# Startup loads merged and moved between queues, the softmax divisor product moved to GpSimd, and the prologue order of the engines rearranged

A Trainium2 kernel in raw Bass, reviewed for correctness before it was run.

## The reference

~~~python
import numpy as np
import jax
import jax.numpy as jnp
def _softmax(x, axis=-1):
    return jax.nn.softmax(x, axis=axis)
def _gelu(x):
    return jax.nn.gelu(x, approximate=True)
def _silu(x):
    return jax.nn.silu(x)
def _sigmoid(x):
    return jax.nn.sigmoid(x)
def _layernorm(x, axis=-1, eps=1e-05):
    m = jnp.mean(x, axis=axis, keepdims=True)
    v = jnp.var(x, axis=axis, keepdims=True)
    return (x - m) / jnp.sqrt(v + eps)
def _scatter_add(tgt, idx, src, axis=0):
    return tgt.at[idx].add(src)
def _segment_sum(src, seg, n):
    return jax.ops.segment_sum(src, seg, n)
kernel_name = 'mk_cond_resid_d2_seqx_r2_655991'
def setup_inputs(seed: int=0):
    np.random.seed(seed)
    _w = jnp.asarray
    def _rec_inputs():
        import jax
        import jax.numpy as jnp
        _rk = jax.random.key(seed)
        x = -0.0003929 + 0.9999 * jax.random.normal(jax.random.fold_in(_rk, 1), (64, 128, 512), jnp.float32)
        _lenS = 128 - jax.random.randint(jax.random.fold_in(_rk, 7), (64,), 0, max(1, 128 // 4) + 1, jnp.int32)
        _lenS2 = 128 - jax.random.randint(jax.random.fold_in(_rk, 8), (64,), 0, max(1, 128 // 4) + 1, jnp.int32)
        itok_B_0_2 = jax.random.randint(jax.random.fold_in(_rk, 11), (64,), 0, 3, jnp.int32)
        itok_B_0_63 = jax.random.randint(jax.random.fold_in(_rk, 12), (64,), 0, 64, jnp.int32)
        return (x, itok_B_0_2, itok_B_0_63)
    x, itok_B_0_2, itok_B_0_63 = _rec_inputs()
    def _L0_cond_setup():
        import jax, jax.numpy as jnp
        import numpy as np
        NEG_INF = -1e+30
        key = jax.random.key(seed)
        k1, k2, k3, k4, k5 = jax.random.split(key, 5)
        B, S, D, A = (16, 512, 512, 128)
        hidden = jax.random.normal(k1, (B, S, D), dtype=jnp.float32)
        W1 = jax.random.normal(k2, (D, A), dtype=jnp.float32) / np.sqrt(D)
        b1 = jax.random.normal(k3, (A,), dtype=jnp.float32) * 0.01
        v = jax.random.normal(k4, (A,), dtype=jnp.float32) / np.sqrt(A)
        prompt_type_ids = jax.random.randint(k5, (B,), 0, 3, dtype=jnp.int32)
        return {'hidden': hidden, 'W1': W1, 'b1': b1, 'v': v, 'prompt_type_ids': prompt_type_ids}
    _L0_cond_all = _L0_cond_setup()
    _L0_cond_in = {k: v for k, v in _L0_cond_all.items() if k in ('W1', 'b1', 'v')}
    del _L0_cond_all
    def _L1_cond_setup():
        import jax, jax.numpy as jnp
        import numpy as np
        NUM_CATEGORIES = 64
        INPUT_DIM = 512
        HIDDEN_DIM = 512
        B = 128
        S = 64
        key = jax.random.key(seed)
        kx, kc, kw = jax.random.split(key, 3)
        x = jax.random.normal(kx, (B, S, INPUT_DIM), dtype=jnp.float32)
        cat_ids = jax.random.randint(kc, (B,), 0, NUM_CATEGORIES, dtype=jnp.int32)
        W = 0.02 * jax.random.normal(kw, (NUM_CATEGORIES, INPUT_DIM, HIDDEN_DIM), dtype=jnp.float32)
        b = jnp.zeros((NUM_CATEGORIES, HIDDEN_DIM), dtype=jnp.float32)
        return {'x': x, 'cat_ids': cat_ids, 'W': W, 'b': b}
    _L1_cond_all = _L1_cond_setup()
    _L1_cond_in = {k: v for k, v in _L1_cond_all.items() if k in ('W', 'b')}
    del _L1_cond_all
    return {'x': x, 'itok_B_0_2': itok_B_0_2, 'itok_B_0_63': itok_B_0_63, 'L0_cond_W1': _L0_cond_in['W1'], 'L0_cond_b1': _L0_cond_in['b1'], 'L0_cond_v': _L0_cond_in['v'], 'L1_cond_W': _L1_cond_in['W'], 'L1_cond_b': _L1_cond_in['b']}
def reference(x, itok_B_0_2, itok_B_0_63, L0_cond_W1, L0_cond_b1, L0_cond_v, L1_cond_W, L1_cond_b):
    import jax
    import jax.numpy as jnp
    def _L0_cond_ref(hidden, W1, b1, v, prompt_type_ids):
        import jax, jax.numpy as jnp
        import numpy as np
        NEG_INF = -1e+30
        B, S, D = hidden.shape
        attn_in = jnp.tanh(jnp.einsum('bsd,da->bsa', hidden, W1) + b1)
        scores = jnp.einsum('bsa,a->bs', attn_in, v)
        idx = jnp.arange(S)
        j = idx[:, None]
        l = idx[None, :]
        prefix_m = l <= j
        postfix_m = l >= j
        cloze_m = l != j
        pt = prompt_type_ids[:, None, None]
        mask = jnp.where(pt == 0, prefix_m[None], jnp.where(pt == 1, postfix_m[None], cloze_m[None]))
        masked_scores = jnp.where(mask, scores[:, None, :], NEG_INF)
        p = jax.nn.softmax(masked_scores, axis=-1)
        cnt = jnp.sum(mask, axis=-1).astype(hidden.dtype)
        pooled = jnp.einsum('bjl,bld->bjd', p, hidden) / cnt[..., None]
        return pooled
    def _L1_cond_ref(x, cat_ids, W, b):
        import jax, jax.numpy as jnp
        import numpy as np
        NUM_CATEGORIES = 64
        INPUT_DIM = 512
        HIDDEN_DIM = 512
        B = 128
        S = 64
        selected_W = W[cat_ids]
        selected_b = b[cat_ids]
        out = jnp.einsum('bsd,bdh->bsh', x, selected_W) + selected_b[:, None, :]
        return out
    x = x + _L0_cond_ref(x, L0_cond_W1, L0_cond_b1, L0_cond_v, itok_B_0_2)
    x = x + _L1_cond_ref(x, itok_B_0_63, L1_cond_W, L1_cond_b)
    return x
_drawn_inputs = setup_inputs
def setup_inputs(seed=0):
    import zlib
    import numpy as np
    out = dict(_drawn_inputs(seed))
    spreads = {'L1_cond_b': (0.0, 0.1)}
    factors = {'L0_cond_W1': 4.115, 'L0_cond_b1': 8.0, 'L0_cond_v': 3.449}
    for name, (base, spread) in spreads.items():
        noise = np.random.default_rng([zlib.crc32(name.encode()), seed]).standard_normal(out[name].shape)
        drawn = base * np.exp(spread * noise) if base else spread * noise
        out[name] = jnp.asarray(drawn.astype(out[name].dtype))
    for name, factor in factors.items():
        out[name] = (out[name] * factor).astype(out[name].dtype)
    return out
~~~

## The kernel before

This version passed the check below.

~~~python
from contextlib import ExitStack
import concourse.bass as bass
from concourse import mybir
ALU = mybir.AluOpType
ACT = mybir.ActivationFunctionType
AXIS_X = mybir.AxisListType.X
F32 = mybir.dt.float32
F32R = mybir.dt.float32r
BF16 = mybir.dt.bfloat16
I32 = mybir.dt.int32
MASKED = -1e30
def program(nc, xg, ids, w1, w, bias, out):
    GROUPS, P, DC, GS = xg.shape
    A = w1.shape[1] // DC
    C = w.shape[0]
    D = w.shape[3]
    S = P
    G = GS // S
    B = GROUPS * G
    assert A == P and w1.shape[1] == DC * A + 2 and D == DC * P and C == P // 2
    HALF = DC // 2
    NX, NT, NW, NH, NL, NZ, NO, NY = 3, 2, 5, 4, 3, 3, 4, 5
    RAW = G
    ctx = ExitStack()
    with ctx:
        def sb(name, shape, dt):
            return ctx.enter_context(nc.sbuf_tensor(name, shape, dt))
        def bank(name):
            return ctx.enter_context(nc.psum_tensor(name, [P, 512], F32))
        def sem(name):
            return ctx.enter_context(nc.semaphore(name))
        x_raw = [sb(f"x_raw{i}", [P, DC, GS], F32) for i in range(NX)]
        xT_hi = [sb(f"xT_hi{i}", [P, DC, GS], F32R) for i in range(NT)]
        xT_lo = [sb(f"xT_lo{i}", [P, DC, GS], F32R) for i in range(NT)]
        w_raw = [sb(f"w_raw{i}", [P, DC, D], F32) for i in range(NW)]
        w_hi = [sb(f"w_hi{i}", [P, DC, D], F32R) for i in range(NH)]
        w_lo = [sb(f"w_lo{i}", [P, DC, D], F32R) for i in range(NL)]
        z_hi = [sb(f"z_hi{i}", [P, D], F32R) for i in range(NZ)]
        z_lo = [sb(f"z_lo{i}", [P, D], F32R) for i in range(NZ)]
        out_sb = [sb(f"out_sb{i}", [P, D], F32) for i in range(NO)]
        attn = sb("attn", [P, GS], F32)
        av_hi = sb("av_hi", [P, GS], F32R)
        av_lo = sb("av_lo", [P, GS], F32R)
        probs = sb("probs", [P, G, S], F32)
        mix_hi = [sb(f"mix_hi{i}", [P, G, S], F32R) for i in range(2)]
        mix_lo = [sb(f"mix_lo{i}", [P, G, S], F32R) for i in range(2)]
        neg_max = sb("neg_max", [P, G], F32)
        row_sum = sb("row_sum", [P, G], F32)
        row_div = sb("row_div", [P, G], F32)
        row_scale = sb("row_scale", [P, G], F32)
        w1_pack = sb("w1_pack", [P, DC * A + 2], F32)
        w1_raw = w1_pack[:, 0:DC * A].rearrange("p (c a) -> p c a", c=DC)
        b1_col = w1_pack[:, DC * A:DC * A + 1]
        v_col = w1_pack[:, DC * A + 1:DC * A + 2]
        w1_hi = sb("w1_hi", [P, DC, A], F32R)
        w1_lo = sb("w1_lo", [P, DC, A], F32R)
        ident = sb("ident", [P, P], F32)
        ident_bf = sb("ident_bf", [P, P], BF16)
        penalty = sb("penalty", [P, 3, S], BF16)
        ones = sb("ones", [P, P], F32R)
        warm = sb("warm", [P, 256], BF16)
        b_raw = sb("b_raw", [P, D], F32)
        b_both = sb("b_both", [P, D], F32R)
        ids_row = sb("ids_row", [1, 2 * B], I32)
        ids_f = sb("ids_f", [1, 2 * B], F32)
        ids_all = sb("ids_all", [P, 2 * B], F32)
        cat_all = ids_all[:, 0:B]
        type_all = ids_all[:, B:2 * B]
        is_prefix = sb("is_prefix", [P, B], F32)
        is_postfix = sb("is_postfix", [P, B], F32)
        row_prefix = sb("row_prefix", [1, B], F32)
        row_postfix = sb("row_postfix", [1, B], F32)
        type_row = sb("type_row", [1, B], I32)
        cat_high = sb("cat_high", [P, B], F32)
        one_hot = sb("one_hot", [P, B], F32R)
        row_i = sb("row_i", [P, 3], I32)
        row_f = sb("row_f", [P, 3], F32)
        seen = sb("seen", [P, B], F32)
        table = sb("table", [P, 1], F32)
        ps_y = [bank(f"ps_y{i}") for i in range(NY)]
        ps_pre = bank("ps_pre")
        ps_scores = bank("ps_scores")
        ps_pT = bank("ps_pT")
        ids_in = sem("ids_in")
        w1_in = sem("w1_in")
        ids_f_ready = sem("ids_f_ready")
        ids_spread = sem("ids_spread")
        ids_ready = sem("ids_ready")
        b_low_in = sem("b_low_in")
        b_high_in = sem("b_high_in")
        x0_in = [sem(f"x0_in{h}") for h in range(2)]
        w0_in = [sem(f"w0_in{h}") for h in range(2)]
        x_in = [sem(f"x_in{i}") for i in range(NX)]
        w_in = [sem(f"w_in{i}") for i in range(NW)]
        out_stored = [sem(f"out_stored{i}") for i in range(NO)]
        pool_step = sem("pool_step")
        consts_ready = sem("consts_ready")
        warm_ready = sem("warm_ready")
        ones_ready = sem("ones_ready")
        setup_step = sem("setup_step")
        kinds_step = sem("kinds_step")
        kinds_ready = sem("kinds_ready")
        row_f_ready = sem("row_f_ready")
        seen_ready = sem("seen_ready")
        w1_hi_ready = sem("w1_hi_ready")
        w1_lo_ready = sem("w1_lo_ready")
        b_hi_ready = sem("b_hi_ready")
        bias_ready = sem("bias_ready")
        wi_ready = sem("wi_ready")
        w_hi_ready = sem("w_hi_ready")
        w_lo_ready = sem("w_lo_ready")
        xT_hi_ready = sem("xT_hi_ready")
        xT_lo_ready = sem("xT_lo_ready")
        pre_done = sem("pre_done")
        attn_ready = sem("attn_ready")
        av_hi_ready = sem("av_hi_ready")
        av_lo_ready = sem("av_lo_ready")
        scores_done = sem("scores_done")
        neg_max_ready = sem("neg_max_ready")
        exp_ready = sem("exp_ready")
        div_ready = sem("div_ready")
        scale_ready = sem("scale_ready")
        probs_ready = sem("probs_ready")
        probsT_done = sem("probsT_done")
        mix_hi_ready = sem("mix_hi_ready")
        mix_lo_ready = sem("mix_lo_ready")
        xw_done = sem("xw_done")
        z_hi_ready = sem("z_hi_ready")
        z_lo_ready = sem("z_lo_ready")
        pz_done = sem("pz_done")
        out_ready = sem("out_ready")
        block = ctx.enter_context(nc.Block())
        halves = [slice(h * HALF, (h + 1) * HALF) for h in range(2)]
        def w_count(k):
            return k - RAW + 1
        def wi_count(k):
            return k + 2
        @block.sync
        def _(sp):
            def load_w(k):
                cat = sp.value_load(ids_row[0:1, k:k + 1], min_val=0, max_val=C - 1)
                if k - NW >= RAW:
                    sp.wait_ge(w_lo_ready, w_count(k - NW))
                elif k >= NW:
                    sp.wait_ge(xw_done, k - NW + 1)
                sp.dma_start(w_raw[k % NW][:], w[bass.ds(cat, 1)].rearrange("a p c h -> p (a c) h"))\
                    .then_inc(w_in[k % NW], 16)
            def load_x(g):
                if g == NX:
                    sp.wait_ge(xw_done, RAW)
                elif g > NX:
                    sp.wait_ge(xT_lo_ready, g - NX)
                    sp.wait_ge(pre_done, g - NX + 1)
                sp.dma_start(x_raw[g % NX][:], xg[g]).then_inc(x_in[g % NX], 16)
            def store(k):
                sp.wait_ge(out_ready, k + 1)
                sp.dma_start(out[k], out_sb[k % NO][:]).then_inc(out_stored[k % NO], 16)
            sp.dma_start(ids_row[:], ids.rearrange("(a n) -> a n", a=1)).then_inc(ids_in, 16)
            sp.dma_start(x_raw[0][:, halves[0], :], xg[0][:, halves[0], :]).then_inc(x0_in[0], 16)
            sp.wait_ge(ids_in, 16)
            cat_0 = sp.value_load(ids_row[0:1, 0:1], min_val=0, max_val=C - 1)
            for h, c in enumerate(halves):
                sp.dma_start(w_raw[0][:, c, :], w[bass.ds(cat_0, 1), :, c, :].rearrange("a p c h -> p (a c) h"))\
                    .then_inc(w0_in[h], 16)
            load_w(1)
            load_w(2)
            load_x(1)
            load_w(3)
            load_w(4)
            load_w(5)
            load_x(2)
            load_w(6)
            for t in range(B + 3):
                g, b = t // G, t % G
                if t >= 3:
                    store(t - 3)
                if b == 3 and g + 3 < GROUPS:
                    load_x(g + 3)
                if t + 2 + NW < B:
                    load_w(t + 2 + NW)
            for slot in range(NO):
                sp.wait_ge(out_stored[slot], 16 * (B // NO + (1 if slot < B % NO else 0)))
        @block.gpsimd
        def _(pool):
            nc.gpsimd.memset(ident[:], 0.0).then_inc(pool_step, 1)
            nc.gpsimd.memset(ident_bf[:], 0.0).then_inc(pool_step, 1)
            nc.gpsimd.memset(penalty[:], 0.0).then_inc(pool_step, 1)
            pool.wait_ge(pool_step, 3)
            nc.gpsimd.affine_select(out=ident[:], in_=ident[:], compare_op=ALU.not_equal, fill=1.0, base=0,
                                    pattern=[[-1, P]], channel_multiplier=1).then_inc(consts_ready, 1)
            nc.gpsimd.affine_select(out=ident_bf[:], in_=ident_bf[:], compare_op=ALU.not_equal, fill=1.0,
                                    base=0, pattern=[[-1, P]], channel_multiplier=1).then_inc(consts_ready, 1)
            nc.gpsimd.affine_select(out=penalty[:, 0, :], in_=penalty[:, 0, :], compare_op=ALU.is_ge,
                                    fill=MASKED, base=0, pattern=[[-1, S]], channel_multiplier=1)\
                .then_inc(consts_ready, 1)
            nc.gpsimd.affine_select(out=penalty[:, 1, :], in_=penalty[:, 1, :], compare_op=ALU.is_ge,
                                    fill=MASKED, base=0, pattern=[[1, S]], channel_multiplier=-1)\
                .then_inc(consts_ready, 1)
            nc.gpsimd.affine_select(out=penalty[:, 2, :], in_=penalty[:, 2, :], compare_op=ALU.not_equal,
                                    fill=MASKED, base=0, pattern=[[-1, S]], channel_multiplier=1)\
                .then_inc(consts_ready, 1)
            nc.gpsimd.iota(row_i[:, 0:1], pattern=[[0, 1]], base=2 - S, channel_multiplier=1)\
                .then_inc(consts_ready, 1)
            nc.gpsimd.iota(row_i[:, 1:2], pattern=[[0, 1]], base=1, channel_multiplier=-1)\
                .then_inc(consts_ready, 1)
            nc.gpsimd.iota(row_i[:, 2:3], pattern=[[0, 1]], base=0, channel_multiplier=1)\
                .then_inc(consts_ready, 1)
            pool.wait_ge(w_in[2], 16)
            pool.dma_start(b_raw[0:C, :], bias).then_inc(b_low_in, 16)
            pool.dma_start(b_raw[C:P, :], bias).then_inc(b_high_in, 16)
        @block.scalar
        def _(act):
            def split_xT_hi(g):
                act.wait_ge(x_in[g % NX], 16 * (g // NX + (1 if g % NX else 0)))
                if g > NT:
                    act.wait_ge(xw_done, G * (g - NT + 1))
                nc.scalar.activation(xT_hi[g % NT][:], x_raw[g % NX][:], ACT.Copy).then_inc(xT_hi_ready, 1)
            def split_w_hi(k):
                act.wait_ge(wi_ready, wi_count(k))
                if k - NH >= RAW:
                    act.wait_ge(xw_done, k - NH + 1)
                nc.scalar.activation(w_hi[k % NH][:], w_raw[k % NW][:], ACT.Copy).then_inc(w_hi_ready, 1)
            def tanh_group(g):
                act.wait_ge(pre_done, g + 1)
                if g >= 1:
                    act.wait_ge(scores_done, g)
                nc.scalar.activation(attn[:], ps_pre[:], ACT.Tanh, bias=b1_col).then_inc(attn_ready, 1)
                act.wait_ge(attn_ready, g + 1)
                nc.scalar.activation(av_hi[:], attn[:], ACT.Copy, scale=v_col).then_inc(av_hi_ready, 1)
            def exp_group(g):
                act.wait_ge(neg_max_ready, g + 1)
                if g >= 1:
                    act.wait_ge(probsT_done, g)
                for i in range(G):
                    last = nc.scalar.activation(probs[:, i, :], ps_scores[:, i * S:(i + 1) * S], ACT.Exp,
                                                bias=neg_max[:, i:i + 1], accum_out=row_sum[:, i:i + 1])
                last.then_inc(exp_ready, 1)
            def scale_group(g):
                act.wait_ge(scale_ready, g + 1)
                for i in range(G):
                    last = nc.scalar.activation(probs[:, i, :], probs[:, i, :], ACT.Copy, scale=row_scale[:, i:i + 1])
                last.then_inc(probs_ready, 1)
            def split_mix_hi(g):
                act.wait_ge(probsT_done, g + 1)
                if g >= 2:
                    act.wait_ge(pz_done, G * (g - 1))
                nc.scalar.activation(mix_hi[g % 2][:], ps_pT[:].rearrange("p (b j) -> p b j", b=G), ACT.Copy)\
                    .then_inc(mix_hi_ready, 1)
            def split_z_hi(k):
                act.wait_ge(xw_done, k + 1)
                if k >= NZ:
                    act.wait_ge(pz_done, k - NZ + 1)
                nc.scalar.activation(z_hi[k % NZ][:], ps_y[k % NY][:], ACT.Copy).then_inc(z_hi_ready, 1)
            def copy_out(k):
                act.wait_ge(pz_done, k + 1)
                if k >= NO:
                    act.wait_ge(out_stored[k % NO], 16 * (k // NO))
                nc.scalar.activation(out_sb[k % NO][:], ps_y[k % NY][:], ACT.Copy).then_inc(out_ready, 1)
            act.dma_start(w1_pack[:], w1).then_inc(w1_in, 16)
            act.dma_start(x_raw[0][:, halves[1], :], xg[0][:, halves[1], :]).then_inc(x0_in[1], 16)
            act.wait_ge(warm_ready, 1)
            nc.scalar.activation(table[:], warm[:, 0:1], ACT.Tanh)
            act.wait_ge(w1_in, 16)
            nc.scalar.activation(w1_hi[:], w1_raw, ACT.Copy).then_inc(w1_hi_ready, 1)
            tanh_group(0)
            split_z_hi(0)
            exp_group(0)
            scale_group(0)
            split_z_hi(1)
            split_xT_hi(1)
            split_z_hi(2)
            split_mix_hi(0)
            act.wait_ge(b_low_in, 16)
            act.wait_ge(b_high_in, 16)
            nc.scalar.activation(b_both[:], b_raw[:], ACT.Copy).then_inc(b_hi_ready, 1)
            tanh_group(1)
            split_w_hi(4)
            split_z_hi(3)
            split_w_hi(5)
            exp_group(1)
            copy_out(0)
            scale_group(1)
            copy_out(1)
            split_xT_hi(2)
            split_w_hi(6)
            split_w_hi(7)
            for k in range(G + 1, B + 3):
                g, b = k // G, k % G
                if k <= B:
                    split_z_hi(k - 1)
                if b == 0 and g < GROUPS:
                    scale_group(g)
                if b == 1 and g < GROUPS:
                    split_mix_hi(g)
                if b == 2 and g + 1 < GROUPS:
                    tanh_group(g + 1)
                if b == 3 and g + 1 < GROUPS:
                    exp_group(g + 1)
                copy_out(k - 3)
                if b == 0 and g + 1 < GROUPS:
                    split_xT_hi(g + 1)
                if k + 3 < B:
                    split_w_hi(k + 3)
        @block.vector
        def _(dve):
            eye = ident[:].rearrange("p (a j) -> p a j", a=1)
            def diagonal(slot):
                return w_raw[slot][:].rearrange("p c (i j) -> p (c i) j", j=P)[:, ::DC + 1, :]
            def add_identity_0(h):
                dve.wait_ge(w0_in[h], 16)
                blocks = diagonal(0)[:, h * HALF:(h + 1) * HALF, :]
                nc.vector.tensor_tensor(blocks, blocks, eye.to_broadcast([P, HALF, P]), ALU.add).then_inc(wi_ready, 1)
            def add_identity(k):
                dve.wait_ge(w_in[k % NW], 16 * (k // NW + (1 if k % NW else 0)))
                nc.vector.tensor_tensor(diagonal(k % NW), diagonal(k % NW), eye.to_broadcast([P, DC, P]), ALU.add)\
                    .then_inc(wi_ready, 1)
            def split_xT_lo(g):
                dve.wait_ge(xT_hi_ready, g)
                nc.vector.tensor_tensor(xT_lo[g % NT][:], x_raw[g % NX][:], xT_hi[g % NT][:].bitcast(F32),
                                        ALU.subtract).then_inc(xT_lo_ready, 1)
            def split_w_lo(k):
                dve.wait_ge(w_hi_ready, w_count(k))
                if k - NL >= RAW:
                    dve.wait_ge(xw_done, k - NL + 1)
                nc.vector.tensor_tensor(w_lo[k % NL][:], w_raw[k % NW][:], w_hi[k % NH][:].bitcast(F32),
                                        ALU.subtract).then_inc(w_lo_ready, 1)
            def split_av_lo(g):
                dve.wait_ge(av_hi_ready, g + 1)
                nc.vector.scalar_tensor_tensor(av_lo[:], attn[:], v_col, av_hi[:].bitcast(F32),
                                               ALU.mult, ALU.subtract).then_inc(av_lo_ready, 1)
            def max_group(g):
                dve.wait_ge(scores_done, g + 1)
                nc.vector.tensor_reduce(neg_max[:], ps_scores[:].rearrange("p (b l) -> p b l", b=G),
                                        AXIS_X, ALU.max, negate=True).then_inc(neg_max_ready, 1)
            def row_scale_group(g):
                dve.wait_ge(exp_ready, g + 1)
                nc.vector.tensor_tensor(row_div[:], row_sum[:], seen[:, G * g:G * (g + 1)], ALU.mult)\
                    .then_inc(div_ready, 1)
                dve.wait_ge(div_ready, g + 1)
                nc.vector.reciprocal(row_scale[:], row_div[:]).then_inc(scale_ready, 1)
            def split_mix_lo(g):
                dve.wait_ge(mix_hi_ready, g + 1)
                nc.vector.tensor_tensor(mix_lo[g % 2][:], ps_pT[:].rearrange("p (b j) -> p b j", b=G),
                                        mix_hi[g % 2][:].bitcast(F32), ALU.subtract).then_inc(mix_lo_ready, 1)
            def split_z_lo(k):
                dve.wait_ge(z_hi_ready, k + 1)
                nc.vector.tensor_tensor(z_lo[k % NZ][:], ps_y[k % NY][:], z_hi[k % NZ][:].bitcast(F32),
                                        ALU.subtract).then_inc(z_lo_ready, 1)
            nc.vector.memset(warm[:], 0.0).then_inc(warm_ready, 1)
            nc.vector.memset(ones[:].bitcast(F32), 1.0).then_inc(ones_ready, 1)
            dve.wait_ge(ids_in, 16)
            nc.vector.tensor_copy(ids_f[:], ids_row[:]).then_inc(ids_f_ready, 1)
            dve.wait_ge(ids_f_ready, 1)
            nc.vector.tensor_scalar(row_prefix[:], ids_f[:, B:2 * B], 0.0, -2.0, ALU.is_equal, ALU.mult)\
                .then_inc(kinds_step, 1)
            nc.vector.tensor_scalar(row_postfix[:], ids_f[:, B:2 * B], 1.0, -1.0, ALU.is_equal, ALU.mult)\
                .then_inc(kinds_step, 1)
            dve.wait_ge(kinds_step, 2)
            nc.vector.scalar_tensor_tensor(type_row[:], row_prefix[:], 2.0, row_postfix[:], ALU.add, ALU.add)\
                .then_inc(kinds_ready, 1)
            dve.wait_ge(ids_spread, 1)
            nc.vector.tensor_copy(ids_all[:], ps_pT[:, 0:2 * B]).then_inc(ids_ready, 1)
            dve.wait_ge(consts_ready, 8)
            nc.vector.tensor_copy(row_f[:], row_i[:]).then_inc(row_f_ready, 1)
            dve.wait_ge(ids_ready, 1)
            nc.vector.tensor_scalar(is_prefix[:], type_all, 0.0, None, ALU.is_equal).then_inc(setup_step, 1)
            nc.vector.tensor_scalar(is_postfix[:], type_all, 1.0, None, ALU.is_equal).then_inc(setup_step, 1)
            dve.wait_ge(w1_hi_ready, 1)
            nc.vector.tensor_tensor(w1_lo[:], w1_raw, w1_hi[:].bitcast(F32), ALU.subtract)\
                .then_inc(w1_lo_ready, 1)
            dve.wait_ge(row_f_ready, 1)
            dve.wait_ge(setup_step, 2)
            nc.vector.tensor_scalar(is_prefix[:], is_prefix[:], row_f[:, 0:1], float(S - 1), ALU.mult, ALU.add)\
                .then_inc(setup_step, 1)
            add_identity_0(0)
            add_identity_0(1)
            dve.wait_ge(setup_step, 3)
            nc.vector.scalar_tensor_tensor(seen[:], is_postfix[:], row_f[:, 1:2], is_prefix[:],
                                           ALU.mult, ALU.add).then_inc(seen_ready, 1)
            nc.vector.tensor_scalar(cat_high[:], cat_all, float(C), row_f[:, 2:3], ALU.add, ALU.is_equal)\
                .then_inc(setup_step, 1)
            split_av_lo(0)
            dve.wait_ge(setup_step, 4)
            nc.vector.scalar_tensor_tensor(one_hot[:], cat_all, row_f[:, 2:3], cat_high[:],
                                           ALU.is_equal, ALU.add).then_inc(bias_ready, 1)
            add_identity(1)
            max_group(0)
            add_identity(2)
            dve.wait_ge(seen_ready, 1)
            row_scale_group(0)
            split_z_lo(0)
            split_z_lo(1)
            split_xT_lo(1)
            add_identity(3)
            split_mix_lo(0)
            add_identity(4)
            dve.wait_ge(b_hi_ready, 1)
            nc.vector.tensor_tensor(b_both[C:P, :], b_raw[C:P, :], b_both[C:P, :].bitcast(F32), ALU.subtract)\
                .then_inc(bias_ready, 1)
            split_av_lo(1)
            add_identity(5)
            split_w_lo(4)
            max_group(1)
            split_z_lo(2)
            split_z_lo(3)
            row_scale_group(1)
            split_w_lo(5)
            add_identity(6)
            add_identity(7)
            split_xT_lo(2)
            split_w_lo(6)
            split_mix_lo(1)
            split_z_lo(4)
            add_identity(8)
            split_w_lo(7)
            add_identity(9)
            for k in range(G + 2, B + 1):
                g, b = k // G, k % G
                if b == 3 and g + 1 < GROUPS:
                    max_group(g + 1)
                if b == 1 and g + 1 < GROUPS:
                    split_xT_lo(g + 1)
                if k + 2 < B:
                    split_w_lo(k + 2)
                if b == 1 and g < GROUPS:
                    split_mix_lo(g)
                if b == 2 and g + 1 < GROUPS:
                    split_av_lo(g + 1)
                split_z_lo(k - 1)
                if k + 4 < B:
                    add_identity(k + 4)
                if b == 3 and g + 1 < GROUPS:
                    row_scale_group(g + 1)
        @block.tensor
        def _(pe):
            def load_kind(n):
                return pe.value_load(type_row[0:1, n:n + 1], min_val=0, max_val=2)
            def hidden_raw(g):
                if g == 0:
                    pe.wait_ge(w1_in, 16)
                else:
                    pe.wait_ge(attn_ready, g)
                    pe.wait_ge(x_in[g], 16)
                for c in range(DC):
                    if g == 0 and c % HALF == 0:
                        pe.wait_ge(x0_in[c // HALF], 16)
                    last = nc.tensor.matmul(ps_pre[:], w1_pack[:, c * A:(c + 1) * A], x_raw[g][:, c, :],
                                            start=(c == 0), stop=(c == DC - 1))
                last.then_inc(pre_done, 1)
            def hidden(g):
                passes = [(w1_hi, xT_hi), (w1_hi, xT_lo), (w1_lo, xT_hi)]
                pe.wait_ge(attn_ready, g)
                pe.wait_ge(xT_lo_ready, g)
                pe.wait_ge(w1_lo_ready, 1)
                for c in range(DC):
                    for i, (wp, xp) in enumerate(passes):
                        last = nc.tensor.matmul(ps_pre[:], wp[:, c, :], xp[g % NT][:, c, :],
                                                start=(c == 0 and i == 0), stop=(c == DC - 1 and i == 2))
                last.then_inc(pre_done, 1)
            def scores_group(g, kinds):
                pe.wait_ge(av_hi_ready, g + 1)
                if g >= 1:
                    pe.wait_ge(exp_ready, g)
                nc.tensor.matmul(ps_scores[:], ones[:], av_hi[:], start=True, stop=False)
                pe.wait_ge(av_lo_ready, g + 1)
                nc.tensor.matmul(ps_scores[:], ones[:], av_lo[:], start=False, stop=False)
                for i in range(G):
                    last = nc.tensor.matmul(
                        ps_scores[:, i * S:(i + 1) * S], ident_bf[:],
                        penalty[:, bass.ds(kinds[i], 1), :].rearrange("p a l -> p (a l)"),
                        start=False, stop=(i == G - 1))
                last.then_inc(scores_done, 1)
            def transpose_probs(g):
                pe.wait_ge(probs_ready, g + 1)
                if g >= 1:
                    pe.wait_ge(mix_lo_ready, g)
                for i in range(G):
                    last = nc.tensor.transpose(ps_pT[:, i * S:(i + 1) * S], probs[:, i, :], ident[:])
                last.then_inc(probsT_done, 1)
            def xw_raw(k):
                for c in range(DC):
                    if k == 0 and c % HALF == 0:
                        pe.wait_ge(wi_ready, c // HALF + 1)
                    elif k >= 1 and c == 0:
                        pe.wait_ge(wi_ready, wi_count(k))
                    last = nc.tensor.matmul(ps_y[k][:], x_raw[0][:, c, k * S:(k + 1) * S], w_raw[k][:, c, :],
                                            start=(c == 0), stop=(c == DC - 1))
                last.then_inc(xw_done, 1)
            def xw(k):
                y, xs, q = ps_y[k % NY], slice((k % G) * S, (k % G + 1) * S), (k // G) % NT
                if k >= NY:
                    pe.wait_ge(out_ready, k - NY + 1)
                pe.wait_ge(w_lo_ready, w_count(k))
                if k == RAW:
                    pe.wait_ge(xT_lo_ready, 1)
                for c in range(DC):
                    nc.tensor.matmul(y[:], xT_hi[q][:, c, xs], w_hi[k % NH][:, c, :], start=(c == 0), stop=False)
                    nc.tensor.matmul(y[:], xT_hi[q][:, c, xs], w_lo[k % NL][:, c, :], start=False, stop=False)
                    last = nc.tensor.matmul(y[:], xT_lo[q][:, c, xs], w_hi[k % NH][:, c, :],
                                            start=False, stop=(c == DC - 1))
                last.then_inc(xw_done, 1)
            def pz(k):
                g, b = k // G, k % G
                y = ps_y[k % NY]
                pe.wait_ge(z_lo_ready, k + 1)
                pe.wait_ge(mix_lo_ready, g + 1)
                mh, ml = mix_hi[g % 2][:, b, :], mix_lo[g % 2][:, b, :]
                nc.tensor.matmul(y[:], mh, z_hi[k % NZ][:], start=False, stop=False, skip_group_check=True)
                nc.tensor.matmul(y[:], ml, z_hi[k % NZ][:], start=False, stop=False, skip_group_check=True)
                nc.tensor.matmul(y[:], mh, z_lo[k % NZ][:], start=False, stop=False, skip_group_check=True)
                nc.tensor.matmul(y[:], one_hot[:, k:k + 1].to_broadcast([P, P]), b_both[:],
                                 start=False, stop=True, skip_group_check=True).then_inc(pz_done, 1)
            def warm_up(products):
                for _ in range(products):
                    nc.tensor.matmul(ps_y[NY - 1][:, 0:256], warm[:, 0:P], warm[:], start=True, stop=True)
            pe.wait_ge(warm_ready, 1)
            warm_up(9)
            pe.wait_ge(ones_ready, 1)
            pe.wait_ge(ids_f_ready, 1)
            nc.tensor.matmul(ps_pT[:, 0:2 * B], ones[0:1, :].bitcast(F32), ids_f[:], start=True, stop=True)\
                .then_inc(ids_spread, 1)
            warm_up(11)
            hidden_raw(0)
            pe.wait_ge(consts_ready, 8)
            xw_raw(0)
            pe.wait_ge(kinds_ready, 1)
            kinds = [load_kind(i) for i in range(G)]
            scores_group(0, kinds)
            xw_raw(1)
            kinds = [load_kind(G), load_kind(G + 1)]
            xw_raw(2)
            kinds += [load_kind(G + 2), load_kind(G + 3)]
            transpose_probs(0)
            hidden_raw(1)
            xw_raw(3)
            scores_group(1, kinds)
            pe.wait_ge(bias_ready, 2)
            pz(0)
            pz(1)
            for k in range(G, B + 2):
                g, b = k // G, k % G
                if k < B:
                    xw(k)
                if k < B and g + 1 < GROUPS:
                    if b == 0:
                        kinds = [load_kind(G * (g + 1))]
                    elif b == 1:
                        kinds += [load_kind(G * (g + 1) + i) for i in (1, 2)]
                    elif b == 2:
                        kinds += [load_kind(G * (g + 1) + 3)]
                pz(k - 2)
                if k < B and b == 0:
                    transpose_probs(g)
                if b == 1 and g + 1 < GROUPS:
                    hidden(g + 1)
                if b == 2 and g + 1 < GROUPS:
                    scores_group(g + 1, kinds)
_INS = ["x", "itok_B_0_2", "itok_B_0_63", "L0_cond_W1", "L0_cond_b1", "L0_cond_v", "L1_cond_W", "L1_cond_b"]
def kernel(**inputs):
    import numpy as np
    import concourse.bacc as bacc
    from concourse.bass_utils import run_bass_kernel_spmd
    nc = bacc.Bacc("TRN2", target_bir_lowering=False, num_devices=1)
    given = {name: np.asarray(inputs[name]) for name in _INS}
    B, S, D = given["x"].shape
    shape = given["x"].shape
    given["x"] = given["x"].reshape(B // 4, 4, S, D // 128, 128).transpose(0, 4, 3, 1, 2)\
        .reshape(B // 4, 128, D // 128, 4 * S)
    w1 = given.pop("L0_cond_W1")
    w1 = w1.reshape(D // 128, 128, w1.shape[1]).transpose(1, 0, 2).reshape(128, -1)
    given["W1_b1_v"] = np.concatenate([w1, given.pop("L0_cond_b1")[:, None], given.pop("L0_cond_v")[:, None]], axis=1)
    given["ids"] = np.concatenate([given.pop("itok_B_0_63"), given.pop("itok_B_0_2")])
    w = given["L1_cond_W"]
    given["L1_cond_W"] = w.reshape(w.shape[0], D // 128, 128, w.shape[2]).transpose(0, 2, 1, 3)
    arrays, args = {}, []
    for name in ("x", "ids", "W1_b1_v", "L1_cond_W", "L1_cond_b"):
        a = np.ascontiguousarray(given[name])
        arrays[f"in_{name}"] = a
        args.append(nc.dram_tensor(f"in_{name}", a.shape, mybir.dt.from_np(a.dtype), kind="ExternalInput").ap())
    out = nc.dram_tensor("out", shape, F32, kind="ExternalOutput").ap()
    program(nc, *args, out)
    r = run_bass_kernel_spmd(nc, [arrays], core_ids=[0])
    return r.results[0]["out"]
~~~

## The change

The change simplifies startup. The first activation group and the first weight matrix each arrive in one whole DMA instead of two halves, using the ordinary `x_in` and `w_in` semaphores, so the special `x0_in`/`w0_in` counts disappear. The id list and the first weight load are issued from the Activation queue, and the bias loads move to the SP queue. The small `row_sum * seen` product goes to the idle GpSimd engine, and the ScalarE and VectorE prologues are unrolled further so that weight splits and copies start earlier. The PE warm-up is shortened to match.

~~~diff
--- before.py
+++ after.py
@@ -17,9 +17,8 @@
     S = P
     G = GS // S
     B = GROUPS * G
     assert A == P and w1.shape[1] == DC * A + 2 and D == DC * P and C == P // 2
-    HALF = DC // 2
     NX, NT, NW, NH, NL, NZ, NO, NY = 3, 2, 5, 4, 3, 3, 4, 5
     RAW = G
     ctx = ExitStack()
     with ctx:
@@ -87,10 +86,8 @@
         ids_spread = sem("ids_spread")
         ids_ready = sem("ids_ready")
         b_low_in = sem("b_low_in")
         b_high_in = sem("b_high_in")
-        x0_in = [sem(f"x0_in{h}") for h in range(2)]
-        w0_in = [sem(f"w0_in{h}") for h in range(2)]
         x_in = [sem(f"x_in{i}") for i in range(NX)]
         w_in = [sem(f"w_in{i}") for i in range(NW)]
         out_stored = [sem(f"out_stored{i}") for i in range(NO)]
         pool_step = sem("pool_step")
@@ -129,13 +126,12 @@
         z_lo_ready = sem("z_lo_ready")
         pz_done = sem("pz_done")
         out_ready = sem("out_ready")
         block = ctx.enter_context(nc.Block())
-        halves = [slice(h * HALF, (h + 1) * HALF) for h in range(2)]
         def w_count(k):
             return k - RAW + 1
         def wi_count(k):
-            return k + 2
+            return k + 1
         @block.sync
         def _(sp):
             def load_w(k):
                 cat = sp.value_load(ids_row[0:1, k:k + 1], min_val=0, max_val=C - 1)
@@ -154,20 +150,17 @@
                 sp.dma_start(x_raw[g % NX][:], xg[g]).then_inc(x_in[g % NX], 16)
             def store(k):
                 sp.wait_ge(out_ready, k + 1)
                 sp.dma_start(out[k], out_sb[k % NO][:]).then_inc(out_stored[k % NO], 16)
-            sp.dma_start(ids_row[:], ids.rearrange("(a n) -> a n", a=1)).then_inc(ids_in, 16)
-            sp.dma_start(x_raw[0][:, halves[0], :], xg[0][:, halves[0], :]).then_inc(x0_in[0], 16)
+            load_x(0)
             sp.wait_ge(ids_in, 16)
-            cat_0 = sp.value_load(ids_row[0:1, 0:1], min_val=0, max_val=C - 1)
-            for h, c in enumerate(halves):
-                sp.dma_start(w_raw[0][:, c, :], w[bass.ds(cat_0, 1), :, c, :].rearrange("a p c h -> p (a c) h"))\
-                    .then_inc(w0_in[h], 16)
             load_w(1)
             load_w(2)
             load_x(1)
             load_w(3)
             load_w(4)
+            sp.dma_start(b_raw[0:C, :], bias).then_inc(b_low_in, 16)
+            sp.dma_start(b_raw[C:P, :], bias).then_inc(b_high_in, 16)
             load_w(5)
             load_x(2)
             load_w(6)
             for t in range(B + 3):
@@ -204,15 +197,19 @@
             nc.gpsimd.iota(row_i[:, 1:2], pattern=[[0, 1]], base=1, channel_multiplier=-1)\
                 .then_inc(consts_ready, 1)
             nc.gpsimd.iota(row_i[:, 2:3], pattern=[[0, 1]], base=0, channel_multiplier=1)\
                 .then_inc(consts_ready, 1)
-            pool.wait_ge(w_in[2], 16)
-            pool.dma_start(b_raw[0:C, :], bias).then_inc(b_low_in, 16)
-            pool.dma_start(b_raw[C:P, :], bias).then_inc(b_high_in, 16)
+            pool.wait_ge(seen_ready, 1)
+            for g in range(GROUPS):
+                pool.wait_ge(exp_ready, g + 1)
+                if g >= 1:
+                    pool.wait_ge(scale_ready, g)
+                nc.gpsimd.tensor_tensor(row_div[:], row_sum[:], seen[:, G * g:G * (g + 1)], ALU.mult)\
+                    .then_inc(div_ready, 1)
         @block.scalar
         def _(act):
             def split_xT_hi(g):
-                act.wait_ge(x_in[g % NX], 16 * (g // NX + (1 if g % NX else 0)))
+                act.wait_ge(x_in[g % NX], 16 * (g // NX + 1))
                 if g > NT:
                     act.wait_ge(xw_done, G * (g - NT + 1))
                 nc.scalar.activation(xT_hi[g % NT][:], x_raw[g % NX][:], ACT.Copy).then_inc(xT_hi_ready, 1)
             def split_w_hi(k):
@@ -255,10 +252,13 @@
                 act.wait_ge(pz_done, k + 1)
                 if k >= NO:
                     act.wait_ge(out_stored[k % NO], 16 * (k // NO))
                 nc.scalar.activation(out_sb[k % NO][:], ps_y[k % NY][:], ACT.Copy).then_inc(out_ready, 1)
+            act.dma_start(ids_row[:], ids.rearrange("(a n) -> a n", a=1)).then_inc(ids_in, 16)
             act.dma_start(w1_pack[:], w1).then_inc(w1_in, 16)
-            act.dma_start(x_raw[0][:, halves[1], :], xg[0][:, halves[1], :]).then_inc(x0_in[1], 16)
+            act.wait_ge(ids_in, 16)
+            cat_0 = act.value_load(ids_row[0:1, 0:1], min_val=0, max_val=C - 1)
+            act.dma_start(w_raw[0][:], w[bass.ds(cat_0, 1)].rearrange("a p c h -> p (a c) h")).then_inc(w_in[0], 16)
             act.wait_ge(warm_ready, 1)
             nc.scalar.activation(table[:], warm[:, 0:1], ACT.Tanh)
             act.wait_ge(w1_in, 16)
             nc.scalar.activation(w1_hi[:], w1_raw, ACT.Copy).then_inc(w1_hi_ready, 1)
@@ -272,20 +272,28 @@
             split_mix_hi(0)
             act.wait_ge(b_low_in, 16)
             act.wait_ge(b_high_in, 16)
             nc.scalar.activation(b_both[:], b_raw[:], ACT.Copy).then_inc(b_hi_ready, 1)
+            split_w_hi(4)
             tanh_group(1)
-            split_w_hi(4)
-            split_z_hi(3)
             split_w_hi(5)
             exp_group(1)
+            split_z_hi(3)
             copy_out(0)
             scale_group(1)
-            copy_out(1)
             split_xT_hi(2)
             split_w_hi(6)
+            split_z_hi(4)
+            split_mix_hi(1)
+            copy_out(1)
             split_w_hi(7)
-            for k in range(G + 1, B + 3):
+            copy_out(2)
+            split_z_hi(5)
+            tanh_group(2)
+            split_w_hi(8)
+            copy_out(3)
+            split_w_hi(9)
+            for k in range(G + 3, B + 3):
                 g, b = k // G, k % G
                 if k <= B:
                     split_z_hi(k - 1)
                 if b == 0 and g < GROUPS:
@@ -305,14 +313,10 @@
         def _(dve):
             eye = ident[:].rearrange("p (a j) -> p a j", a=1)
             def diagonal(slot):
                 return w_raw[slot][:].rearrange("p c (i j) -> p (c i) j", j=P)[:, ::DC + 1, :]
-            def add_identity_0(h):
-                dve.wait_ge(w0_in[h], 16)
-                blocks = diagonal(0)[:, h * HALF:(h + 1) * HALF, :]
-                nc.vector.tensor_tensor(blocks, blocks, eye.to_broadcast([P, HALF, P]), ALU.add).then_inc(wi_ready, 1)
             def add_identity(k):
-                dve.wait_ge(w_in[k % NW], 16 * (k // NW + (1 if k % NW else 0)))
+                dve.wait_ge(w_in[k % NW], 16 * (k // NW + 1))
                 nc.vector.tensor_tensor(diagonal(k % NW), diagonal(k % NW), eye.to_broadcast([P, DC, P]), ALU.add)\
                     .then_inc(wi_ready, 1)
             def split_xT_lo(g):
                 dve.wait_ge(xT_hi_ready, g)
@@ -332,11 +336,8 @@
                 dve.wait_ge(scores_done, g + 1)
                 nc.vector.tensor_reduce(neg_max[:], ps_scores[:].rearrange("p (b l) -> p b l", b=G),
                                         AXIS_X, ALU.max, negate=True).then_inc(neg_max_ready, 1)
             def row_scale_group(g):
-                dve.wait_ge(exp_ready, g + 1)
-                nc.vector.tensor_tensor(row_div[:], row_sum[:], seen[:, G * g:G * (g + 1)], ALU.mult)\
-                    .then_inc(div_ready, 1)
                 dve.wait_ge(div_ready, g + 1)
                 nc.vector.reciprocal(row_scale[:], row_div[:]).then_inc(scale_ready, 1)
             def split_mix_lo(g):
                 dve.wait_ge(mix_hi_ready, g + 1)
@@ -371,23 +372,21 @@
             dve.wait_ge(row_f_ready, 1)
             dve.wait_ge(setup_step, 2)
             nc.vector.tensor_scalar(is_prefix[:], is_prefix[:], row_f[:, 0:1], float(S - 1), ALU.mult, ALU.add)\
                 .then_inc(setup_step, 1)
-            add_identity_0(0)
-            add_identity_0(1)
             dve.wait_ge(setup_step, 3)
             nc.vector.scalar_tensor_tensor(seen[:], is_postfix[:], row_f[:, 1:2], is_prefix[:],
                                            ALU.mult, ALU.add).then_inc(seen_ready, 1)
             nc.vector.tensor_scalar(cat_high[:], cat_all, float(C), row_f[:, 2:3], ALU.add, ALU.is_equal)\
                 .then_inc(setup_step, 1)
-            split_av_lo(0)
             dve.wait_ge(setup_step, 4)
             nc.vector.scalar_tensor_tensor(one_hot[:], cat_all, row_f[:, 2:3], cat_high[:],
                                            ALU.is_equal, ALU.add).then_inc(bias_ready, 1)
+            add_identity(0)
+            split_av_lo(0)
             add_identity(1)
             max_group(0)
             add_identity(2)
-            dve.wait_ge(seen_ready, 1)
             row_scale_group(0)
             split_z_lo(0)
             split_z_lo(1)
             split_xT_lo(1)
@@ -396,26 +395,30 @@
             add_identity(4)
             dve.wait_ge(b_hi_ready, 1)
             nc.vector.tensor_tensor(b_both[C:P, :], b_raw[C:P, :], b_both[C:P, :].bitcast(F32), ALU.subtract)\
                 .then_inc(bias_ready, 1)
+            split_w_lo(4)
             split_av_lo(1)
             add_identity(5)
-            split_w_lo(4)
             max_group(1)
+            split_w_lo(5)
+            row_scale_group(1)
             split_z_lo(2)
             split_z_lo(3)
-            row_scale_group(1)
-            split_w_lo(5)
             add_identity(6)
             add_identity(7)
             split_xT_lo(2)
             split_w_lo(6)
             split_mix_lo(1)
             split_z_lo(4)
             add_identity(8)
             split_w_lo(7)
+            split_av_lo(2)
             add_identity(9)
-            for k in range(G + 2, B + 1):
+            split_z_lo(5)
+            split_w_lo(8)
+            add_identity(10)
+            for k in range(G + 3, B + 1):
                 g, b = k // G, k % G
                 if b == 3 and g + 1 < GROUPS:
                     max_group(g + 1)
                 if b == 1 and g + 1 < GROUPS:
@@ -441,10 +444,8 @@
                 else:
                     pe.wait_ge(attn_ready, g)
                     pe.wait_ge(x_in[g], 16)
                 for c in range(DC):
-                    if g == 0 and c % HALF == 0:
-                        pe.wait_ge(x0_in[c // HALF], 16)
                     last = nc.tensor.matmul(ps_pre[:], w1_pack[:, c * A:(c + 1) * A], x_raw[g][:, c, :],
                                             start=(c == 0), stop=(c == DC - 1))
                 last.then_inc(pre_done, 1)
             def hidden(g):
@@ -478,11 +479,9 @@
                     last = nc.tensor.transpose(ps_pT[:, i * S:(i + 1) * S], probs[:, i, :], ident[:])
                 last.then_inc(probsT_done, 1)
             def xw_raw(k):
                 for c in range(DC):
-                    if k == 0 and c % HALF == 0:
-                        pe.wait_ge(wi_ready, c // HALF + 1)
-                    elif k >= 1 and c == 0:
+                    if c == 0:
                         pe.wait_ge(wi_ready, wi_count(k))
                     last = nc.tensor.matmul(ps_y[k][:], x_raw[0][:, c, k * S:(k + 1) * S], w_raw[k][:, c, :],
                                             start=(c == 0), stop=(c == DC - 1))
                 last.then_inc(xw_done, 1)
@@ -518,9 +517,9 @@
             pe.wait_ge(ones_ready, 1)
             pe.wait_ge(ids_f_ready, 1)
             nc.tensor.matmul(ps_pT[:, 0:2 * B], ones[0:1, :].bitcast(F32), ids_f[:], start=True, stop=True)\
                 .then_inc(ids_spread, 1)
-            warm_up(11)
+            warm_up(7)
             hidden_raw(0)
             pe.wait_ge(consts_ready, 8)
             xw_raw(0)
             pe.wait_ge(kinds_ready, 1)
~~~

## The check

The check is the build for the chip, then a run in the instruction-level simulator with its race detector on. The run must end, and the outputs must be finite and agree with the reference within bounds. The ways it can end:

A. it passes
B. a data race: two accesses to the same memory (SBUF, PSUM or DRAM) that nothing orders, a PSUM bank conflict among them
C. a semaphore race: a wait that different increments can meet, or an increment or clear that is not ordered with a wait and can change what the wait sees
D. deadlock or hang: instructions wait on each other for ever, whether the build finds the cycle, the simulator stops, or the run times out
E. NaN or inf turns up in an output or on the way
F. wrong values: finite, but they differ from the reference by more than the check allows
G. a read of memory that was never written or still holds another tile's data, or an access out of bounds
H. the build refuses the kernel: no space, an operand or instruction that the hardware rules do not allow, or a check of the builder such as low-precision accumulation
I. the chip stops the program with an error

## The review, before the run

**x_raw[0], first group.** The writer is now `load_x(0)` on SP, which increments `x_in[0]` by 16. The readers are `hidden_raw(0)` and `xw_raw(0..3)` on PE.

In `hidden_raw` the wait `pe.wait_ge(x_in[g], 16)` sits in the `else:` branch. For g == 0 the only wait is `pe.wait_ge(w1_in, 16)`. The old per-half `x0_in` waits inside the loop were deleted and nothing replaced them.

An indirect order could still save it, so each earlier PE wait needs a source:
- `warm_ready` and `ones_ready` come from VectorE memsets.
- `ids_f_ready` comes from the `ids_row` DMA on the Activation queue.
- `w1_in` comes from the `w1_pack` DMA, also on the Activation queue.

None of these follows completion of the SP load of x. `xw_raw(0)` adds `consts_ready` and `wi_ready` >= 1. The latter follows `w_in[0]`, again an Activation-queue DMA.

A search for any wait on `x_in[0]` finds only `split_xT_hi(g)` for g = 3, 6 and so on, with counts of 32 and up. No instruction waits for 16 on `x_in[0]`. The Trainium skill's page "DMA: Bandwidth & Descriptors" says that only the full completion count shows the data has landed.

The transfer is 128 × 4 × 512 × 4 bytes = 1 MiB, against about 257 KiB for `w1_pack`. Sixteen warm-up matmuls of 256 columns take about 3.4 µs at the cold clock, which is comparable to the load time. Even if x lands first, that is timing and not an ordering. The read of `x_raw[0]` by the first `hidden_raw(0)` matmul therefore races with the DMA write. This is the place that deserves the least trust.

**w_raw[0].** The Activation-queue DMA increments `w_in[0]`. `add_identity(0)` waits 16 × (0 + 1), and PE waits `wi_count(0)` = 1. `load_w(5)` waits `xw_done` >= 1 before refilling the slot. The later counts `16 * (k // NW + 1)` match. Safe.

**ids_row.** SP and the Activation engine both wait `ids_in` before `value_load`, and VectorE waits before its copy. Safe.

**x slots 1 and 2.** `hidden_raw(1)` waits `x_in[1]`. The counts in `split_xT_hi`, `16 * (g // NX + 1)`, agree with one load per use of a slot. Safe.

**row_div, row_sum, row_scale.**
- GpSimd waits `seen_ready`, then `exp_ready` g+1, and `scale_ready` g before overwriting `row_div`.
- VectorE waits `div_ready` g+1 before the reciprocal.
- `exp_group(g+1)` overwrites `row_sum` only after `max_group(g+1)`, which VectorE issues after `row_scale_group(g)` has waited for GpSimd.
- The reciprocal of g+1 follows `exp_ready` g+2, which follows `scale_group(g)`.

Safe. All operands are in SBUF, so GpSimd may access them.

**b_raw.** Two SP DMAs with separate semaphores, both waited by ScalarE before `b_both`. Safe.

**Prologue against loop start.** ScalarE unrolls k = 5 and 6: `split_z_hi` 4 and 5, `split_mix_hi(1)`, `tanh_group(2)`, `copy_out` 2 and 3, `split_w_hi` 8 and 9. It resumes at G + 3 = 7. VectorE unrolls k = 6: `split_av_lo(2)`, `split_z_lo(5)`, `split_w_lo(8)`, `add_identity(10)`, and also resumes at 7. No step is lost or repeated.

**Deadlock.**
- `split_w_hi(4)` before `tanh_group(1)` needs `add_identity(4)`, which depends on `split_mix_lo(0)` and not on `tanh_group(1)`.
- `row_scale_group(1)` needs `exp_group(1)`, which precedes `split_z_hi(3)`.
- `xw(5)` needs `copy_out(0)`, whose own wait is for `pz(0)` only.
- `scores_group(2)` needs `split_av_lo(2)`, which needs `xw_done` 5, already past.

No cycle found.

**PSUM and numerics.** Bank reuse waits (`out_ready`, `attn_ready`, `exp_ready`, `mix_lo_ready`) are unchanged, and so is the arithmetic.

Chances: A 3%, B 86%, C 2%, D 2%, E 2%, F 1%, G 3%, H 1%, I 0%.

Forecast: B

## The result

The version failed with a data race.

~~~text
RaceCondition: Single-core race (core 0)
READ(x_raw0) without proper synchronization with prior op WRITE(x_raw0) that updates x_in0 to 16, but this READ only waited on x_in0 >= 0. The prior op is SDMA packets on HWDGE queue of SP (qSPDynamicHW) engines 0,1,2,3,4,5,6,7,8,9,10,11,12,13,14,15 (#0 on engine 0).
Prior Instruction I-52 :  SP DMACopy out=[dt.float32@x_raw0_set:[[2048, 128], [1, 2048]]] in=[dt.float32@in_x_set:[[2048, 128], [1, 2048]]] queue=qSPDynamicHW mode=Copy oob_is_err=True cce_op=AluOpType.bypass single_packet=False ant_dge_precooked=True  update:S[x_in0]+=16
Current Instruction I-2807 :  PE Matmult wait:S[w1_in]>=16 out=[dt.float32@ps_pre_set:[[512, 128], [1, 512]]] in=[dt.float32@x_raw0_set:[[2048, 128], [1, 512]], dt.float32@w1_pack_set:[[514, 128], [1, 128]]] start_tensor_calc=True stop_tensor_calc=False tile_size=(128, 128) tile_position=(0, 0) 
~~~

## The repair

A later version passed the same check. Against the failing version:

~~~diff
--- before.py
+++ after.py
@@ -443,7 +443,7 @@
                     pe.wait_ge(w1_in, 16)
                 else:
                     pe.wait_ge(attn_ready, g)
-                    pe.wait_ge(x_in[g], 16)
+                pe.wait_ge(x_in[g], 16)
                 for c in range(DC):
                     last = nc.tensor.matmul(ps_pre[:], w1_pack[:, c * A:(c + 1) * A], x_raw[g][:, c, :],
                                             start=(c == 0), stop=(c == DC - 1))
~~~

## Why

The fault is in `hidden_raw`, at its first trip. The old kernel loaded group 0 of x in two halves, and PE waited for each half inside the loop with `pe.wait_ge(x0_in[c // HALF], 16)`. The change replaces the halves by `load_x(0)`, which increments `x_in[0]` by 16, and deletes those two loop lines.

The wait that could have taken over, `pe.wait_ge(x_in[g], 16)`, stays inside the `else:` branch. For g == 0 the branch taken holds only `pe.wait_ge(w1_in, 16)`. The write therefore moved to `x_in[0]`, and PE never waits on that semaphore at 16.

The tool message matches line by line.
- The prior instruction is an SP DMA that writes all 2048 elements per partition of `x_raw0` with `S[x_in0]+=16`. That is `load_x(0)`.
- The current instruction is a PE matmul that reads the first 512 columns of `x_raw0` and the first 128 columns of `w1_pack`, writes `ps_pre`, and has `start_tensor_calc=True`. Only `hidden_raw` pairs `w1_pack` with `x_raw`, and `x_raw0` with the start flag means g = 0, c = 0.
- Its printed wait is `S[w1_in]>=16` alone, and the checker says it "only waited on x_in0 >= 0", which is no wait at all.

No other wait orders the pair indirectly. Before this matmul PE waits on `warm_ready` and `ones_ready`, which follow VectorE memsets. It also waits on `ids_f_ready` and `w1_in`, which follow the `ids_row` and `w1_pack` DMAs on the Activation queue. None of these follows the SP transfer. The only waiter on `x_in[0]` is `split_xT_hi(g)` on ScalarE, first at g = 3 with count 32.

The later reads of `x_raw[0]` in `xw_raw(0)` to `xw_raw(3)` had no wait on `x_in[0]` either. The run reports only the first read.

The repair moves `pe.wait_ge(x_in[g], 16)` out of the branch, so both trips execute it. For g = 0 PE now waits until the full increment of `load_x(0)` has arrived. For g = 1 nothing changes. The `xw_raw` reads come later in PE's program, behind the same wait.

The count cannot be met by another load. The next load of slot 0, `load_x(3)`, is issued only after `sp.wait_ge(xw_done, RAW)`, and PE reaches four `xw_done` increments only after `hidden_raw(0)`. The repair therefore supplies the missing order and does not merely silence the checker.

The repair is that one line, and the version with it passed the same check. The rest of the change therefore has no part in this failure:
- the new count `k + 1` in `wi_count`;
- the counts with `+ 1` in `split_xT_hi` and `add_identity`;
- the move of the `row_div` product to GpSimd;
- the bias loads on SP;
- the ids and first weight loads on the Activation queue;
- the reordered prologues and `warm_up(7)`.

The evidence does not settle how the transfer and the matmul would be timed on hardware, nor which values the failing version would have produced.

## On a chip

It could do harm on a chip. The Trainium skill's page "DMA: Bandwidth & Descriptors" says that only the full semaphore count shows that a DMA's data has landed, so the first matmuls could read old bytes of `x_raw0` and give wrong scores for group 0. Whether they would in practice depends on whether the 1 MiB load beats the warm-up and the `w1_pack` load, which nothing shown measures.

## The review in hindsight

The forecast was right, with the exact cause. The deciding step was to follow the branch for g == 0 instead of trusting that `pe.wait_ge(x_in[g], 16)` covers both trips. The review then traced each earlier PE wait to its source, and searched for any waiter of 16 on `x_in[0]` and found none. It also refused to accept a possible early arrival of the data as an order.

One clearance was thinner than stated. "`scores_group(2)` needs `split_av_lo(2)`, which needs `xw_done` 5, already past" leaves out much of the chain. `split_av_lo(2)` waits for `tanh_group(2)`. On ScalarE that stands after `split_z_hi(5)`, which needs `xw_done` 6, and after `copy_out(2)`, which needs `pz_done` 3. It also needs `pre_done` 3 from `hidden(2)`. PE issues all of these before `scores_group(2)`, so the conclusion holds, and the repaired version's run agrees.

## What to carry to other kernels

When a special first-trip load is folded into the ordinary load, list every reader that waited on the old semaphore and find its wait on the new one, with the trip number put into each `if`. An ordinary wait that sits in the branch for later trips does not cover trip 0. A wait on the semaphore of a DMA on another queue, or work placed in front as a delay, does not by itself order a read after this DMA. Trace the order back to a wait for the full count on this DMA's own semaphore, made by the reader or by something the reader waits for, and check that no other increment can make up that count.
